# A change to a kernel

A Trainium2 kernel in raw Bass. Each change is traced through the code before it is run; then its result is given, and at the end why.

## The inputs

From the reference program:

~~~python
kernel_name = 'mk_seq_preln_d4_jaxref_r8_fb8ea1'
~~~

The reference program's inputs, by name, type and shape:

~~~text
L0_attn_x: float32 [4, 1024, 128]
L0_attn_W_Q: float32 [128, 128]
L0_attn_W_K: float32 [128, 128]
L0_attn_W_V: float32 [128, 128]
L0_attn_W_O: float32 [128, 128]
L0_ffn_w_gate: float32 [128, 8]
L0_ffn_w_expert: float32 [128, 128]
L0_ffn_b_expert: float32 [128]
L1_attn_qkv_w: float32 [3072, 128]
L1_attn_z_w: float32 [1024, 128]
L1_attn_b_w: float32 [8, 128]
L1_attn_a_w: float32 [8, 128]
L1_attn_conv_w: float32 [3072, 1, 4]
L1_attn_dt_bias: float32 [8]
L1_attn_A_log: float32 [8]
L1_attn_norm_w: float32 [128]
L1_attn_out_w: float32 [128, 1024]
L1_ffn_Wqkv: float32 [6, 128, 3072]
L1_ffn_q_scale: float32 [6, 64]
L1_ffn_k_scale: float32 [6, 64]
L1_ffn_Wo: float32 [6, 1024, 128]
L1_ffn_ln_g: float32 [6, 128]
L1_ffn_ln_b: float32 [6, 128]
L1_ffn_W1: float32 [6, 128, 682]
L1_ffn_b1: float32 [6, 682]
L1_ffn_W2: float32 [6, 341, 128]
L1_ffn_b2: float32 [6, 128]
L2_ffn_gate_w: float32 [8, 128]
L2_ffn_w1: float32 [8, 256, 128]
L2_ffn_w2: float32 [8, 128, 256]
L2_ffn_w3: float32 [8, 256, 128]
L3_attn_Wq: float32 [128, 128]
L3_attn_Wk: float32 [128, 128]
L3_attn_Wv: float32 [128, 128]
L3_attn_Wb: float32 [128, 4]
L3_attn_conv_q_w: float32 [128, 4]
L3_attn_conv_k_w: float32 [128, 4]
L3_attn_conv_v_w: float32 [128, 4]
L3_attn_local_w: float32 [128, 7]
L3_attn_mid_w: float32 [128, 25]
L3_attn_r_w1: float32 [184, 368]
L3_attn_r_b1: float32 [368]
L3_attn_r_w2: float32 [368, 16]
L3_attn_r_b2: float32 [16]
L3_attn_mix_w: float32 [4, 32]
L3_attn_onorm_w: float32 [32]
L3_attn_Wo: float32 [128, 128]
L3_ffn_router_w: float32 [8, 128]
L3_ffn_router_b: float32 [8]
L3_ffn_expert_w: float32 [8, 128, 128]
L3_ffn_expert_b: float32 [8, 128]
~~~

## The kernel

This version passes the check below. Parts that the changes do not touch are left out, as marked.

~~~python
from contextlib import ExitStack
import numpy as np
import concourse.bass as bass
from concourse import mybir
F32 = mybir.dt.float32
U32 = mybir.dt.uint32
ACT = mybir.ActivationFunctionType
ALU = mybir.AluOpType
AX = mybir.AxisListType
ds = bass.ds
P = 128
BATCH = 4
BLOCKS = 8
TILES = BATCH * BLOCKS
SEQ = BLOCKS * P
# ... lines 16 to 18 left out
class Stage:
# ... lines 20 to 26 left out
    def sb(self, name, shape, dt=F32):
        return self.ctx.enter_context(self.nc.sbuf_tensor(f"{self.name}_{name}", shape, dt))
    def ps(self, name, shape=(P, 512)):
        return self.ctx.enter_context(self.nc.psum_tensor(f"{self.name}_{name}", list(shape), F32))
    def sems(self, names):
        made = {n: self.ctx.enter_context(self.nc.semaphore(f"{self.name}_{n}")) for n in names.split()}
        nums = sorted(sem.num for sem in made.values())
        starts = [n for n in nums if n - 1 not in nums]
        ends = [n + 1 for n in nums if n + 1 not in nums]
        self.ranges = [range(a, b) for a, b in zip(starts, ends)]
        return made
    def end_step(self):
        for r in self.ranges:
            self.nc.gpsimd.sem_clear(r)
        self.nc.all_engine_barrier(sem_only=True)
# ... lines 42 to 47 left out
class Chain:
    def __init__(self, engine, sem):
        self.engine, self.sem, self.n = engine, sem, 0
    def __call__(self, ins):
        self.n += 1
        ins.then_inc(self.sem, 1)
        self.engine.wait_ge(self.sem, self.n)
def tile(X, i):
    return X[:, ds(i, 1), :].rearrange("p a d -> p (a d)")
# ... lines 57 to 63 left out
        with nc.Block(no_gpsimd_drain=True) as block:
            @block.sync
            def _(sp):
                sp.dma_start(X[:], x.rearrange("b (t p) d -> p (b t) d", p=P)).then_inc(s["loaded"], 16)
                sp.dma_start(c.all[:], consts).then_inc(s["loaded"], 16)
                sp.wait_ge(s["loaded"], 32)
# ... lines 70 to 79 left out
        with nc.Block(no_gpsimd_drain=True) as block:
# ... lines 81 to 121 left out
            def _(pe):
                for n in range(TILES // G):
                    pe.wait_ge(s["xn_ready"], n + 1)
                    if n >= 4:
                        pe.wait_ge(s["xnt_done"], n - 3)
                    for j in range(G):
                        last = pe.transpose(turned[:, n % 4, j * P:(j + 1) * P], XN[:, n * G + j, :], c.ident)
                    last.then_inc(s["turned_ready"], 1)
# ... lines 130 to 135 left out
        with nc.Block(no_gpsimd_drain=True) as block:
            @block.sync
            def _(sp):
                for n, (dst, src) in enumerate(pairs):
                    a, b = src.shape
                    sp.dma_start(raw[0:a, n, 0:b], src).then_inc(s["loaded"], 16)
            @block.tensor
            def _(pe):
                pe.wait_ge(s["loaded"], 16 * len(pairs))
                for n, (dst, src) in enumerate(pairs):
                    a, b = src.shape
                    if n >= 4:
                        pe.wait_ge(s["copied"], n - 3)
                    pe.transpose(turned[0:b, n % 4, 0:a], raw[0:a, n, 0:b], c.ident[0:a, 0:a]).then_inc(s["turned_ready"], 1)
            @block.vector
            def _(v):
                for n, (dst, src) in enumerate(pairs):
                    a, b = src.shape
                    v.wait_ge(s["turned_ready"], n + 1)
                    v.tensor_copy(dst, turned[0:b, n % 4, 0:a]).then_inc(s["copied"], 1)
                v.wait_ge(s["copied"], len(pairs))
# ... lines 157 to 159 left out
HG = 4
ROWS = P // HG
# ... lines 162 to 242 left out
                def _(sp):
                    sp.dma_start(slopes[:], alibi).then_inc(s["loaded"], 16)
                @block.gpsimd
                def _(g):
                    g.memset(Qtok[:], 0.0).then_inc(s["q_zeroed"], 1)
                    g.wait_ge(s["q_zeroed"], 1)
                    g.memset(Qtok[:, :, :, :, SLOPE_ROW:SLOPE_ROW + 1], 1.0).then_inc(s["q_zeroed"], 1)
                    g.memset(Qtok[:, :, :, :, MAX_ROW:MAX_ROW + 1], HEADROOM).then_inc(s["q_zeroed"], 1)
                    g.wait_ge(s["q_zeroed"], 3)
# ... lines 252 to 266 left out
def causal_heads(nc, st, X, XNT, c, WT, WOT, Qtok, Ktok, Vaug, pv):
# ... lines 268 to 271 left out
    E = st.sb("E", [P, 3, HG, 512])
# ... lines 273 to 288 left out
    with nc.Block(no_gpsimd_drain=True) as block:
        @block.tensor
        def _(pe):
# ... lines 292 to 331 left out
            def score(n, r, half):
                o = take_slot(("score", n, r, half))
                for t, k, w, at in SCORE_ROUNDS[r]:
                    for i in range(2):
                        j = 2 * half + i
                        rows = slice(j * ROWS, (j + 1) * ROWS)
# ... lines 338 to 340 left out
            def again(n, r, half):
                for j in WEIGH_HEADS[half]:
                    o = take_ring(("weigh", n, r, j))
                    rows = slice(j * ROWS, (j + 1) * ROWS)
# ... lines 345 to 348 left out
            def weigh(n, r):
# ... lines 350 to 429 left out
        def _(a):
# ... lines 431 to 444 left out
            def exps(n, r):
# ... lines 446 to 500 left out
        def _(v):
# ... lines 502 to 509 left out
            def row_max(n, r, half):
# ... lines 511 to 514 left out
                diag = [at + w - P for t, k, w, at in pieces if k == t // 4]
# ... lines 516 to 542 left out
            def add_output(b, k):
                key = ("out", b, k)
                v.wait_ge(s["ring_full"], plan.ring[key] + 1)
                mine = X[:, b * BLOCKS + 4 * k:b * BLOCKS + 4 * k + 4, :]
# ... lines 547 to 579 left out
        at = st.sb("at", [P, TILES, 8], U32)
# ... lines 581 to 587 left out
        with nc.Block(no_gpsimd_drain=True) as block:
            @block.sync
            def _(sp):
                sp.dma_start(wg[:], w_gate).then_inc(s["loaded"], 16)
                sp.dma_start(we[:], w_expert).then_inc(s["loaded"], 16)
                sp.dma_start(bias[:], b_expert.rearrange("(a d) -> a d", a=1)).then_inc(s["loaded"], 16)
                sp.wait_ge(s["loaded"], 48)
            @block.scalar
            def _(a):
                a.wait_ge(s["shifted"], 1)
                a.activation(ex[:], ex[:], ACT.Exp).then_inc(s["exps"], 1)
# ... lines 599 to 662 left out
TAPS = 4
RMS_EPS = 1e-6
LEVELS = [1, 2, 4, 8, 16, 32, 64]
def l1_gates_stage(nc, XNT, c, a_b_wT, rows, g_all, beta_all):
    H = HEADS1
# ... lines 668 to 674 left out
        with nc.Block(no_gpsimd_drain=True) as block:
            @block.tensor
            def _(pe):
                pe.matmul(flat(pr[:]), c.ones[0:1, :], rows, start=True, stop=True).then_inc(s["rows_ps"], 1)
                for j in range(TILES):
                    last = pe.matmul(ab[:, j, :], XNT[:, j * P:(j + 1) * P], a_b_wT, start=True, stop=True)
                last.then_inc(s["ab_ps"], 1)
# ... lines 682 to 709 left out
                v.tensor_tensor(g_all[:], relu[:], bc[:, :, H:].broadcast_to(full), ALU.mult).then_inc(s["done"], 1)
                v.wait_ge(s["done"], 1)
        st.end_step()
def l1_attention_stage(nc, X, XNT, c, d):
    H = HEADS1
    xnt4 = XNT[:].rearrange("p (b s) -> p b s", b=BATCH)
    with Stage(nc, "a1") as outer:
# ... lines 717 to 720 left out
        rows = outer.sb("rows", [1, 2 * H])
# ... lines 722 to 727 left out
                def _(sp):
                    sp.dma_start(rows[:, 0:H], d["L1_attn_dt_bias"].rearrange("(a d) -> a d", a=1)).then_inc(s["loaded"], 16)
                    sp.dma_start(rows[:, H:2 * H], d["L1_attn_A_log"].rearrange("(a d) -> a d", a=1)).then_inc(s["loaded"], 16)
                    sp.dma_start(half_norm[:, 0:1], d["L1_attn_norm_w"].rearrange("(d a) -> d a", a=1)).then_inc(s["loaded"], 16)
                    sp.dma_start(small[:], d["const_small_masks"]).then_inc(s["loaded"], 16)
                    sp.wait_ge(s["loaded"], 64)
                @block.vector
                def _(v):
                    v.wait_ge(s["loaded"], 64)
                    v.tensor_scalar(half_norm[:, 1:2], half_norm[:, 0:1], 0.5, None, ALU.mult).then_inc(s["done"], 1)
                    v.wait_ge(s["done"], 1)
# ... lines 739 to 743 left out
        S = outer.sb("S", [P, G, P])
# ... lines 745 to 748 left out
        xs = outer.sb("xs", [P, 2, G, P + TAPS - 1])
# ... lines 750 to 756 left out
                def _(pe):
                    for n, m in enumerate((c.upto, c.after, c.ones)):
                        last = pe.matmul(sums[:, n, 0:TILES * H], m, flat(g_all[:]), start=True, stop=True)
                    last.then_inc(s["sums_ps"], 1)
                @block.scalar
                def _(a):
                    a.wait_ge(s["sums_ps"], 1)
                    a.activation(decays[:].rearrange("p n t h -> p n (t h)"), sums[:, :, 0:TILES * H],
                                 ACT.Exp).then_inc(s["decays_ready"], 1)
                    a.wait_ge(s["decays_ready"], 1)
                @block.vector
                def _(v):
                    v.memset(XT[:], 0.0)
                    v.memset(T64[:], 0.0)
                    v.memset(S[:], 0.0)
                    v.memset(hist[:, :, :, 0:TAPS - 1], 0.0)
                    v.tensor_scalar(nb_all[:], beta_all[:], -1.0, None, ALU.mult)
                    v.memset(eps[:], RMS_EPS).then_inc(s["zeroed"], 1)
                    v.wait_ge(s["zeroed"], 1)
# ... lines 776 to 779 left out
SMALL = 5
# ... lines 781 to 783 left out
def delta_chunk_steps(nc, st, X, xnt4, c, d, w, raw_w, taps, half_norm, S, hist, g_all, beta_all, nb_all, XT, T64, xs, eps,
# ... lines 785 to 788 left out
    ga, E, sb, Eincl, Estrict = (st.sb(n, four) for n in ("ga", "E", "sb", "Eincl", "Estrict"))
# ... lines 790 to 814 left out
    with nc.Block(no_gpsimd_drain=True) as block:
# ... lines 816 to 1022 left out
        def _(a):
            def keep_weights(n, part):
# ... lines 1025 to 1027 left out
                if part == 0:
# ... lines 1029 to 1031 left out
                    for i in reversed(range(TAPS)):
                        last = a.activation(raw_w[:, 2 if i == 0 else 4 + i, :], raw_w[:, 2, :], ACT.Copy,
                                            scale=taps[:, n % 2, 2, i:i + 1])
# ... lines 1035 to 1128 left out
                        g.tensor_copy(xs[:, j % 2, :, T0:], xnt4[:, :, 0:P]).then_inc(s["xs_ready"], 1)
                    else:
                        g.tensor_copy(xs[:, j % 2], xnt4[:, :, at - T0:at + P]).then_inc(s["xs_ready"], 1)
# ... lines 1132 to 1165 left out
        def _(v):
            chain = Chain(v, s["chain"])
            ident = small[:, SMALL:SMALL + 1, :].broadcast_to(tiny)
            for step in range(steps):
# ... lines 1170 to 1224 left out
                if e is not None:
                    v.wait_ge(s["out_ps"], e + 1)
                    mine = X[:].rearrange("p (b t) d -> p b t d", b=G)[:, :, e % BLOCKS, :]
                    v.tensor_tensor(mine, bank[4][:], mine, ALU.add).then_inc(s["added"], 1)
# ... lines 1229 to 1283 left out
HDW = 64
# ... lines 1285 to 1287 left out
HALFW = P // 2
# ... lines 1289 to 1296 left out
        last = g.tensor_tensor(scaled[:, 2 * n], rope[:, 2 * n], qks[:, n:n + 1, :].broadcast_to([P, BLOCKS + 1, HDW]), ALU.mult)
# ... lines 1298 to 1302 left out
def l1_ffn_stage(nc, X, padded, XNT, c, d):
    Y = padded[:, 1:TILES + 1, :]
# ... lines 1305 to 1320 left out
                def _(sp):
                    sp.dma_start(rope[:], d["const_rope"]).then_inc(s["loaded"], 16)
                    sp.dma_start(band[:], d["const_band"]).then_inc(s["loaded"], 16)
                    sp.dma_start(shifts[:], d["const_shifts"]).then_inc(s["loaded"], 16)
                    sp.dma_start(has_prev[:], d["const_has_prev"]).then_inc(s["loaded"], 16)
                    sp.wait_ge(s["loaded"], 64)
# ... lines 1327 to 1354 left out
                def _(sp):
                    loads = attention_loads(0)
                    for dst, src in loads:
                        sp.dma_start(dst, src).then_inc(s["loaded"], 16)
                    sp.wait_ge(s["loaded"], 16 * len(loads))
                @block.gpsimd
                def _(g):
                    g.wait_ge(s["loaded"], 16 * len(attention_loads(0)))
                    scale_rotation(g, scaled, rope, qks).then_inc(s["scaled_ready"], 1)
                    g.wait_ge(s["scaled_ready"], 1)
# ... lines 1365 to 1375 left out
            s = st.sems("added")
            with nc.Block(no_gpsimd_drain=True) as block:
                @block.vector
                def _(v):
                    v.tensor_tensor(X[:], X[:], Y, ALU.add).then_inc(s["added"], 1)
                    v.wait_ge(s["added"], 1)
            st.end_step()
def window_attention_steps(nc, st, Y, XNT, c, scaled, band, has_prev, shifts, wqkv, wo, loads):
    H, A, W = HEADSW, HEADSW // 2, P // WINDOW
# ... lines 1385 to 1393 left out
    norm = st.sb("norm", [P, 2, H])
    rnorm = st.sb("rnorm", [P, 2, H])
# ... lines 1396 to 1399 left out
    smax, total, rtotal = (st.sb(n, [P, H]) for n in ("smax", "total", "rtotal"))
# ... lines 1401 to 1428 left out
    def pipeline_step(block, k, turn_in=None, project=None, score=None, attend=None):
# ... lines 1430 to 1432 left out
        def before(engine, name, each=1):
# ... lines 1434 to 1451 left out
        def _(g):
# ... lines 1453 to 1462 left out
            if project is not None:
                for n, (part_in, summed, rnorm_in, done) in enumerate((("k_part", "k_sum", "k_rnorm", "k_rot"),
# ... lines 1465 to 1470 left out
                    g.tensor_tensor(rot[:, at], rot[:, at], spread(rnorm[:, at, :], HDW), ALU.mult).then_inc(s[done], 1)
# ... lines 1472 to 1483 left out
        def _(a):
            def square(n, ready, done):
                now(a, ready)
                a.activation(sq[:, n].rearrange("p h d -> p (h d)"), two_banks(front, bank[n]),
                             ACT.Square).then_inc(s[done], 1)
            def root(n, ready, done):
                now(a, ready)
                a.activation(norm[:, n, :], norm[:, n, :], ACT.Sqrt).then_inc(s[done], 1)
            if attend is not None:
# ... lines 1493 to 1495 left out
                a.activation(flat(pc[:]), flat(sc[:]), ACT.Exp, scale=QK_SCALE).then_inc(s["probs_ready"], 1)
# ... lines 1497 to 1501 left out
            if attend is not None:
                now(a, "pT_ps")
                before(a, "o_ps")
                a.activation(flat(pT[:]), two_banks(back, 0), ACT.Copy).then_inc(s["pT_ready"], 1)
            if turn_in is not None:
                now(a, "xsT_ps")
                before(a, "v_ps")
                a.activation(xsT[:, u, :], back[:, 1, 0:P], ACT.Copy).then_inc(s["xsT_ready"], 1)
            if project is not None:
                now(a, "v_ps")
                before(a, "v_moved", 16 * MOVES)
                a.activation(v_all[:, w, :], two_banks(front, bank[K]), ACT.Copy).then_inc(s["v_ready"], 1)
# ... lines 1514 to 1516 left out
                a.activation(kT[:, w, :, WINDOW:KEYS],
                             front[:, bank[K]:bank[K] + 2, :].rearrange("p k (h n) -> p (k h) n", n=P),
                             ACT.Copy).then_inc(s["kT_ready"], 1)
            if attend is not None:
                now(a, "oT_ps")
                a.activation(flat(oT[:]), two_banks(back, 0), ACT.Copy).then_inc(s["oT_ready"], 1)
# ... lines 1523 to 1526 left out
            if project is not None:
                now(a, "qT_ps")
                a.activation(qT[:, w], front[:, bank[Q]:bank[Q] + 2, :].rearrange("p k (h n) -> p (k h) n", n=P),
                             ACT.Copy).then_inc(s["qT_ready"], 1)
        @block.tensor
        def _(pe):
            def product(n, first, done, slot):
# ... lines 1534 to 1536 left out
                last.then_inc(s[done], 1)
            def turn(n, first, done):
# ... lines 1539 to 1541 left out
                last.then_inc(s[done], 1)
# ... lines 1543 to 1616 left out
        def _(v):
            def rotate(n, ready, turned, done):
# ... lines 1619 to 1631 left out
                last.then_inc(s[done], 1)
            def invert(n, root_in, done):
                now(v, root_in)
                v.tensor_tensor(norm[:, n, :], norm[:, n, :], least[:], ALU.max).then_inc(s[done], 1)
                v.wait_ge(s[done], 2 * project + 1)
                v.reciprocal(rnorm[:, n, :], norm[:, n, :]).then_inc(s[done], 1)
            def square_sums(n, norm_in, used):
                before(v, used, 2)
                v.tensor_reduce(norm[:, n, :], sq[:, n], AX.X, ALU.add).then_inc(s[norm_in], 1)
            def add_out(n):
                mine = Y[:, ds(n + 1, 1), :].rearrange("p a d -> p (a d)")
                v.wait_ge(s["out_ps"], n + 1)
                v.tensor_tensor(mine, back[:, 0, 0:P], mine, ALU.add).then_inc(s["added"], 1)
# ... lines 1645 to 1650 left out
            if attend is not None:
                now(v, "probs_ready")
                v.tensor_reduce(total[:], pc[:], AX.X, ALU.add).then_inc(s["total_in"], 1)
                now(v, "total_in")
                v.reciprocal(rtotal[:], total[:]).then_inc(s["total_ready"], 1)
# ... lines 1656 to 1659 left out
            if attend is not None:
                now(v, "o_ps")
                now(v, "total_ready")
                v.tensor_tensor(by_parity(o[:]), back[:].rearrange("p k (a d) -> p k a d", d=HDW),
                                rtotal[:].rearrange("p (a k) -> p k a", k=2).unsqueeze(3).broadcast_to([P, 2, A, HDW]),
                                ALU.mult).then_inc(s["o_ready"], 1)
            if project is not None:
                invert(Q, "q_root", "q_rnorm")
            if score is not None:
# ... lines 1669 to 1671 left out
                v.tensor_tensor(by_parity(sc[:]), scored[:].rearrange("p k (a x) -> p k a x", x=LOOK),
                                band[:, ds(score % BLOCKS, 1), :].unsqueeze(1).broadcast_to([P, 2, A, LOOK]),
                                ALU.add).then_inc(s["sc_ready"], 1)
                now(v, "sc_ready")
                v.tensor_reduce(smax[:], sc[:], AX.X, ALU.max).then_inc(s["max_ready"], 1)
            if attend == TILES - 1:
                add_out(attend)
                v.wait_ge(s["added"], TILES)
    with nc.Block(no_gpsimd_drain=True) as block:
        @block.sync
        def _(sp):
            for dst, src in loads:
                sp.dma_start(dst, src).then_inc(s["units_loaded"], 16)
            sp.wait_ge(s["zeroed"], 3)
        @block.gpsimd
        def _(g):
            for buffer in (y[:, 1], kT[:, 0, :, 0:WINDOW], v_all[:, 1]):
                last = g.memset(buffer, 0.0).then_inc(s["zeroed"], 1)
        @block.vector
        def _(v):
            v.memset(least[:], 1e-12)
            v.memset(Y[:, 0:1, :], 0.0)
            v.memset(Y[:, TILES + 1:TILES + 3, :], 0.0)
            v.memset(primed[:], 0.0).then_inc(s["pads_zeroed"], 1)
            v.wait_ge(s["pads_zeroed"], 1)
        @block.scalar
        def _(a):
            a.wait_ge(s["pads_zeroed"], 1)
        @block.tensor
        def _(pe):
            pe.wait_ge(s["zeroed"], 3)
# ... lines 1703 to 1708 left out
        def _(sp):
            sp.wait_ge(s["units_loaded"], 16 * len(loads))
    st.end_step()
def geglu_steps(nc, st, Y, c, shifts, w1, w2, b1, gb, loads, scaled, rope, qks):
# ... lines 1713 to 1722 left out
    s = st.sems("ones_set shifted stats_done aggr_done var_ready std_ready rstd_done xn_ready xn_ps xnT_ready a_ps g_ps "
                "gate_ready hid_ready out_ps added "
                "next_loaded next_scaled")
    with nc.Block(no_gpsimd_drain=True) as block:
        @block.sync
        def _(sp):
            for dst, src in loads:
                sp.dma_start(dst, src).then_inc(s["next_loaded"], 16)
            if loads:
                sp.wait_ge(s["next_loaded"], 16 * len(loads))
        def tiles_of(i):
            return slice(i * G, (i + 1) * G)
        @block.gpsimd
        def _(g):
            g.memset(hid[:, :, 2, :], 1.0).then_inc(s["ones_set"], 1)
            g.wait_ge(s["ones_set"], 1)
            if loads:
                g.wait_ge(s["next_loaded"], 16 * len(loads))
                scale_rotation(g, scaled, rope, qks).then_inc(s["next_scaled"], 1)
                g.wait_ge(s["next_scaled"], 1)
        @block.scalar
        def _(a):
            def root(i):
                a.wait_ge(s["var_ready"], i + 1)
                a.activation(std[:], var[:], ACT.Sqrt).then_inc(s["std_ready"], 1)
# ... lines 1748 to 1754 left out
            def keep_turned(i):
                a.wait_ge(s["xn_ps"], i + 1)
                a.activation(xnT[:, i % 2, :], xnp[:], ACT.Identity, scale=gb[:, 0:1],
# ... lines 1758 to 1768 left out
        def _(pe):
            def shift(i):
# ... lines 1771 to 1773 left out
                rows = xf[:, :, HALFW:P]
                pe.matmul(rows, shifts[:, 0, :], Y[:, tiles_of(i), HALFW:P], start=True, stop=False)
                if i % PER_BATCH == 0:
                    pe.matmul(rows[:, 1:G, :], shifts[:, 1, :], Y[:, t0:t0 + G - 1, HALFW:P], start=False, stop=True)
                else:
                    pe.matmul(rows, shifts[:, 1, :], Y[:, t0 - 1:t0 + G - 1, HALFW:P], start=False, stop=True)
                pe.matmul(xf[:, :, 0:HALFW], c.ident, Y[:, tiles_of(i), 0:HALFW], start=True,
                          stop=True).then_inc(s["shifted"], 1)
            def turn(i):
# ... lines 1783 to 1785 left out
                for j in range(G):
                    last = pe.transpose(xnp[:, j * P:(j + 1) * P], xn[:, j, :], c.ident)
# ... lines 1788 to 1798 left out
            def narrow(i, js):
                pe.wait_ge(s["hid_ready"], 3 * i + 3)
                if i >= 2:
                    pe.wait_ge(s["added"], i - 1)
# ... lines 1803 to 1812 left out
            pe.wait_ge(s["ones_set"], 1)
# ... lines 1814 to 1828 left out
        def _(v):
# ... lines 1830 to 1840 left out
            def normalize(i):
                v.wait_ge(s["std_ready"], i + 1)
                v.reciprocal(rstd[:], std[:]).then_inc(s["rstd_done"], 1)
# ... lines 1844 to 1850 left out
            def multiply(i, n):
                k0, k1 = PIECES[n]
                m = 3 * i + n
                if m == 2:
                    v.wait_ge(s["ones_set"], 1)
# ... lines 1856 to 1860 left out
                                       scalar=b1[0:k1 - k0, 0, n:n + 1], in1=gate[0:k1 - k0, n, :],
                                       op0=ALU.add, op1=ALU.mult).then_inc(s["hid_ready"], 1)
            def accumulate(i):
                v.wait_ge(s["out_ps"], i + 1)
                v.tensor_tensor(Y[:, tiles_of(i), :], outp[:, i % 2], Y[:, tiles_of(i), :], ALU.add).then_inc(s["added"], 1)
            measure(0)
            normalize(0)
            for i in range(GROUPS):
                if i + 1 < GROUPS:
                    measure(i + 1)
                multiply(i, 0)
                if i + 1 < GROUPS:
                    normalize(i + 1)
                multiply(i, 1)
                multiply(i, 2)
                if i >= 1:
                    accumulate(i - 1)
            accumulate(GROUPS - 1)
            v.wait_ge(s["added"], GROUPS)
    st.end_step()
# ... lines 1881 to 1972 stand in the diff
    with Stage(nc, "f2") as outer:
        gT = outer.sb("gT", [P, EXPERTS])
        w1T = outer.sb("w1T", [P, EXPERTS, WIDTH2])
        w3T = outer.sb("w3T", [P, EXPERTS, WIDTH2])
        w2T = outer.sb("w2T", [P, EXPERTS, 2, P])
        for n, pairs in enumerate((
            [(gT[:], gate_w)] + [(w1T[:, e, k * P:(k + 1) * P], w1[e, k * P:(k + 1) * P, :])
                                 for e in range(EXPERTS) for k in range(2)],
            [(w3T[:, e, k * P:(k + 1) * P], w3[e, k * P:(k + 1) * P, :]) for e in range(EXPERTS) for k in range(2)],
            [(w2T[:, e, k, :], w2[e, :, k * P:(k + 1) * P]) for e in range(EXPERTS) for k in range(2)],
        )):
            load_turned(nc, f"f2w{n}", pairs, c)
        with Stage(nc, "f2s") as st:
            full = [P, TILES, EXPERTS]
            NG = TILES // G
            lg, size, gap, first, second, rest = (st.sb(n, full) for n in ("lg", "size", "gap", "first", "second", "rest"))
            ex1, ex2, lim1, lim2 = (st.sb(n, full) for n in ("ex1", "ex2", "lim1", "lim2"))
            weight = st.sb("weight", full)
            top = st.sb("top", [P, TILES, 8])
            at = st.sb("at", [P, TILES, 8], U32)
# ... lines 1993 to 2001 left out
            s = st.sems("logits_ready shifted1 exps h1_ready h3_ready th_ready act_ready y_ready y_used chain")
            work = [(g, e) for g in range(NG) for e in range(EXPERTS)]
            with nc.Block(no_gpsimd_drain=True) as block:
                @block.scalar
                def _(a):
                    a.wait_ge(s["shifted1"], 1)
                    a.activation(ex1[:], ex1[:], ACT.Exp)
                    a.activation(ex2[:], ex2[:], ACT.Exp).then_inc(s["exps"], 1)
                    for n in range(2 * len(work)):
# ... lines 2011 to 2013 left out
                        a.activation(th[:, n % 2, :], h1[:, n % 2, :], ACT.Tanh, scale=0.5).then_inc(s["th_ready"], 1)
                @block.tensor
                def _(pe):
# ... lines 2017 to 2029 left out
                    for i, (g, e) in enumerate(work):
                        xs = XNT[:, g * G * P:(g + 1) * G * P]
                        for k in range(2):
# ... lines 2033 to 2035 left out
                            pe.matmul(h1[:, n % 2, :], w1T[:, e, k * P:(k + 1) * P], xs, start=True,
                                      stop=True).then_inc(s["h1_ready"], 1)
                            pe.matmul(h3[:, n % 2, :], w3T[:, e, k * P:(k + 1) * P], xs, start=True,
# ... lines 2039 to 2043 left out
                def _(v):
                    step = Chain(v, s["chain"])
# ... lines 2046 to 2072 left out
                    v.wait_ge(s["exps"], 1)
                    v.tensor_tensor(ex1[:], ex1[:], lim1[:], ALU.mult)
                    step(v.tensor_tensor(ex2[:], ex2[:], lim2[:], ALU.mult))
                    v.tensor_reduce(total[:, 0, :], ex1[:], AX.X, ALU.add)
                    step(v.tensor_reduce(total[:, 1, :], ex2[:], AX.X, ALU.add))
                    step(v.reciprocal(mult[:], total[:]))
# ... lines 2079 to 2109 left out
            st.end_step()
# ... lines 2111 to 2113 left out
PATHS = 4
# ... lines 2115 to 2119 left out
def l3_attention_stage(nc, X, XN, XNT, c, d):
    with Stage(nc, "a3") as outer:
        outs = outer.sb("outs", [P, TILES, PATHS, P])
        with Stage(nc, "a3x") as st:
            l3_paths_stage(nc, st, XN, XNT, c, d, outs)
# ... lines 2125 to 2127 left out
CHUNKS3 = SEQ // CHUNK3
PER = P // CHUNK3
def l3_paths_stage(nc, outer, XN, XNT, c, d, outs):
# ... lines 2131 to 2136 left out
    qk = outer.sb("qk", [P, 2, BATCH, SEQ])
    bp, nbp = (outer.sb(n, [P, BATCH, CHUNKS3]) for n in ("bp", "nbp"))
    rnq = outer.sb("rnq", [P, BATCH, BLOCKS, HEADS3])
    k_tok = XN.rearrange("p (c u) (b d) -> p c (u b) d", u=1, b=BATCH)
    with Stage(nc, "a3w") as st:
        s = st.sems("loaded scaled")
        with nc.Block(no_gpsimd_drain=True) as block:
            @block.sync
            def _(sp):
                loads = [(proj[:, n, :], d[f"L3_attn_W{w}"]) for n, w in enumerate("qkv")]
                loads += [(taps[:, n, :], d[f"L3_attn_conv_{w}_w"]) for n, w in enumerate("qkv")]
                loads += [(wb[:], d["L3_attn_Wb"]), (wide_taps[:, 0:LOCAL], d["L3_attn_local_w"]),
                          (wide_taps[:, LOCAL:], d["L3_attn_mid_w"]), (small[:], d["const_small_masks"])]
                for dst, src in loads:
                    sp.dma_start(dst, src).then_inc(s["loaded"], 16)
                sp.wait_ge(s["loaded"], 16 * len(loads))
            @block.vector
            def _(v):
                for i, mask in enumerate((c.strict, c.upto)):
                    for h in range(HEADS3):
                        v.tensor_copy(within[quarter(h), i, 0, :], mask[quarter(h), quarter(h)])
                v.wait_ge(s["loaded"], 160)
                v.tensor_scalar(taps[:], taps[:], 0.5, None, ALU.mult).then_inc(s["scaled"], 1)
                v.wait_ge(s["scaled"], 1)
        st.end_step()
    with Stage(nc, "a3p") as st:
        raw = st.sb("raw", [P, 3, TAPS - 1 + SEQ])
        act = st.sb("act", [P, 3, SEQ])
        vh = st.sb("vh", [P, MID - 1 + SEQ])
        lm = st.sb("lm", [P, SEQ])
        for b in range(BATCH):
# ... lines 2168 to 2171 left out
def l3_paths_steps(nc, st, XNT, c, b, proj, wb, taps, wide_taps, raw, act, qk, vh, lm, bp, nbp, rnq, k_tok, outs):
    rawp = st.ps("rawp", (P, 3, SEQ))
    mid = st.ps("mid", (P, SEQ))
# ... lines 2175 to 2177 left out
    s = st.sems("raw_ready raw_copied conv_ready th_ready silu_ready sq_ready small_ps tanh_ready sums_ready "
                "roots_ready ktok_ps ktok_kept vtok_ps vtok_kept path_ps path_kept path_ready chain")
    mine = slice(b * BLOCKS, (b + 1) * BLOCKS)
    QS, KS, BS = (slice(n * CHUNKS3, (n + 1) * CHUNKS3) for n in range(3))
    def by_tile(ap):
        return ap.rearrange("p (t n) -> p t n", n=P)
    with nc.Block(no_gpsimd_drain=True) as block:
# ... lines 2185 to 2231 left out
        def _(a):
            for n in range(3):
                a.wait_ge(s["raw_ready"], n + 1)
                a.activation(raw[:, n, TAPS - 1:], rawp[:, n, :], ACT.Copy).then_inc(s["raw_copied"], 1)
# ... lines 2236 to 2240 left out
            for n in range(2):
                a.wait_ge(s["silu_ready"], n + 1)
                a.activation(act[:, n, :], qk[:, n, b, :], ACT.Square).then_inc(s["sq_ready"], 1)
            a.wait_ge(s["ktok_ps"], 1)
            a.activation(k_tok[:, :, b, :], rawp[:, 0].rearrange("p (n e) -> p n e", e=CHUNK3),
                         ACT.Copy).then_inc(s["ktok_kept"], 1)
            a.wait_ge(s["small_ps"], 1)
            a.activation(tb[:], rawp[:, 2, BS], ACT.Tanh, scale=0.5).then_inc(s["tanh_ready"], 1)
            a.wait_ge(s["sums_ready"], 1)
            a.activation(root[:], ss[:], ACT.Sqrt).then_inc(s["roots_ready"], 1)
            mean = rnq[:, b].rearrange("p t h -> p (t h)")
            a.activation(mean, mean, ACT.Sqrt).then_inc(s["roots_ready"], 1)
            a.wait_ge(s["path_ps"], 1)
            a.activation(outs[:, mine, 3, :], by_tile(rawp[:, 1]), ACT.Copy).then_inc(s["path_kept"], 1)
            a.wait_ge(s["path_ps"], 2)
            a.activation(outs[:, mine, 0, :], by_tile(rawp[:, 2]), ACT.Copy).then_inc(s["path_kept"], 1)
            a.wait_ge(s["path_ps"], 3)
            a.activation(outs[:, mine, 1, :], by_tile(mid[:]), ACT.Copy).then_inc(s["path_kept"], 1)
# ... lines 2259 to 2305 left out
def l3_chunk_steps(nc, st, c, small, within, qk, bp, nbp, rnq, k_tok, outs):
    H = HEADS3
# ... lines 2308 to 2310 left out
    sb, N, T, Zt = (st.sb(n, tiny) for n in ("sb", "N", "T", "Zt"))
    lev = st.sb("lev", [P, SMALL] + tiny[1:])
    AT, XT = (st.sb(n, [P, 2] + tiny[1:]) for n in ("AT", "XT"))
    S, R, u = (st.sb(n, [P, BATCH, 32]) for n in ("S", "R", "u"))
# ... lines 2315 to 2318 left out
    s = st.sems("gq_ps sb_ready N_ready lev_ready zt_ps zt_ready T_ready x_ps X_ready AT_ready k_ps R_ready u_ps u_ready s_ps "
# ... lines 2320 to 2324 left out
    with nc.Block(no_gpsimd_drain=True) as block:
        @block.tensor
        def _(pe):
# ... lines 2328 to 2337 left out
            for step in range(steps):
# ... lines 2339 to 2376 left out
                def learn(n):
# ... lines 2378 to 2382 left out
                    each(ms, per_batch(sps), lambda p, m: k_tok[p, k, m % BATCH, :], per_batch(u)).then_inc(s["s_ps"], 1)
# ... lines 2384 to 2386 left out
                if q is not None:
                    if q >= 1:
                        pe.wait_ge(s["AT_ready"], q)
                    each(every, lambda p, m: gq[p, m, :, :], chan(1, q),
                         lambda p, m: qk[p, :, m % BATCH, tokens(q, m)]).then_inc(s["gq_ps"], 1)
# ... lines 2392 to 2436 left out
        def _(v):
            ident = small[:, SMALL:SMALL + 1, :].broadcast_to(tiny)
# ... lines 2439 to 2441 left out
            for step in range(steps):
# ... lines 2443 to 2457 left out
                def weigh(n):
                    if r is None:
                        return
                    k = PER * r + n
                    v.wait_ge(s["u_ps"], k + 1)
                    if n >= 1:
                        v.wait_ge(s["s_ps"], k)
                    v.tensor_tensor(u[:], ups[:], bp[:, :, k:k + 1].broadcast_to([P, BATCH, 32]),
                                    ALU.mult).then_inc(s["u_ready"], 1)
# ... lines 2467 to 2506 left out
def l3_router_stage(nc, outer, X, XNT, c, d, outs):
# ... lines 2508 to 2515 left out
    row = outer.sb("row", [1, P])
# ... lines 2517 to 2520 left out
    with Stage(nc, "a3v") as st:
        pr = st.ps("pr", (P, P))
        s = st.sems("loaded row_ps done")
        with nc.Block(no_gpsimd_drain=True) as block:
# ... lines 2525 to 2539 left out
            def _(pe):
                pe.wait_ge(s["loaded"], 16 * 13)
                pe.matmul(pr[:], c.ones[0:1, :], row[:], start=True, stop=True).then_inc(s["row_ps"], 1)
            @block.vector
            def _(v):
# ... lines 2545 to 2549 left out
                for n, (k0, k1) in enumerate(HC):
                    rows = min(k1, HIDDEN3) - k0
# ... lines 2552 to 2555 left out
    with Stage(nc, "a3s") as st:
        sq4 = st.sb("sq4", [P, G, PATHS, P])
        prod = st.sb("prod", [P, G, NP, P])
        mean, square, dev = (st.sb(n, [P, G, PATHS, HEADS3]) for n in ("mean", "square", "dev"))
# ... lines 2560 to 2579 left out
        with nc.Block(no_gpsimd_drain=True) as block:
# ... lines 2581 to 2635 left out
            def _(a):
                def squares(g):
# ... lines 2638 to 2715 left out
                    v.tensor_tensor(at, outp[:], at, ALU.add).then_inc(s["added"], 1)
# ... lines 2717 to 2778 left out
                    v.tensor_tensor(mw[:], mw[:], spread(r1[:], HD3), ALU.mult).then_inc(s["out_ready"], 1)
# ... lines 2780 to 2796 left out
                def _(sp):
                    sp.dma_start(rb[:], router_b.rearrange("(a d) -> a d", a=1)).then_inc(s["loaded"], 16)
                    sp.wait_ge(s["zeroed"], 1)
                    for k in range(G):
                        sp.dma_start(eb[k * CH:k * CH + EXPERTS, k, :], expert_b).then_inc(s["loaded"], 16)
                    sp.wait_ge(s["loaded"], 16 * (G + 1))
                @block.vector
                def _(v):
                    v.memset(eb[:], 0.0).then_inc(s["zeroed"], 1)
                    v.memset(choice[:], 0.0)
# ... lines 2807 to 2811 left out
            at = st.sb("at", [P, TILES, 8], U32)
# ... lines 2813 to 2864 left out
                def _(a):
                    a.wait_ge(s["shifted"], 1)
                    a.activation(ex[:], ex[:], ACT.Exp).then_inc(s["exps"], 1)
                    for n in range(2):
                        a.wait_ge(s["ct_ps"], n + 1)
                        a.activation(turned[:, n * G:(n + 1) * G, :], ctp[:], ACT.Copy).then_inc(s["ct_kept"], 1)
                    a.wait_ge(s["ct_kept"], 2)
# ... lines 2872 to 2898 left out
                        v.tensor_tensor(at_g, sums[:, g % 2], at_g, ALU.add).then_inc(s["added"], 1)
# ... lines 2900 to 2913 left out
def build(nc, d, out, stages):
    with ExitStack() as ctx:
        def sb(name, shape):
            return ctx.enter_context(nc.sbuf_tensor(name, shape, F32))
        X = sb("X", [P, TILES, P])
# ... lines 2919 to 2921 left out
        for k, stage in enumerate(SUBLAYERS):
            if k in stages:
                with ExitStack() as inner:
                    padded = inner.enter_context(nc.sbuf_tensor(f"XN{k}", [P, TILES + 3, P], F32))
                    XN = padded[:, 1:TILES + 1, :]
                    XNT = inner.enter_context(nc.sbuf_tensor(f"XNT{k}", [P, TILES * P], F32))
# ... lines 2928 to 2933 left out
                def _(sp):
                    sp.dma_start(out.rearrange("b (t p) d -> p (b t) d", p=P), X[:]).then_inc(s["stored"], 16)
                    sp.wait_ge(s["stored"], 16)
# ... lines 2937 to 2955 left out
def more_constants():
    j, i = np.arange(P)[:, None], np.arange(P)[None, :]
    masks = [(j // (2 * n) == i // (2 * n)) & (j // n % 2 == 0) & (i // n % 2 == 1) for n in LEVELS]
    row, col = np.arange(P)[:, None], np.arange(P)[:, None] // 32 * 32 + np.arange(32)[None, :]
# ... lines 2960 to 2965 left out
    scale = ((half + 0.4 * HDW) / (1.4 * HDW)).astype(np.float64)[None, :] ** power[:, None]
# ... lines 2967 to 2984 left out
def constants():
    i = np.arange(P)
    row, col = i[:, None], i[None, :]
    squares = {
# ... lines 2989 to 3018 left out
~~~

## The check

Each version is built for the chip and then run in the instruction-level simulator with its race detector on. The run must end, and the outputs must be finite and agree with the reference within bounds. A version can fail by a data race, a semaphore race, a deadlock, NaN or inf, wrong values, a read of memory that it has not written, or a refusal by the build. The simulator fills memory that was never written with NaN and refuses most reads of bytes that still belong to an earlier tile.

## Change 1, to the kernel above

~~~diff
--- before.py
+++ after.py
@@ -1881,92 +1881,156 @@
 COS_EPS = 1e-8
 def l2_attention_stage(nc, X, XN, XNT, c):
     with Stage(nc, "a2") as st:
-        xs = st.sb("xs", [P, SEQ])
-        xv = st.sb("xv", [P, BLOCKS, P + 1])
-        squares = st.sb("squares", [P, BLOCKS, P])
-        norm2, norm, rnorm, rtotal = (st.sb(n, [P, BLOCKS]) for n in ("norm2", "norm", "rnorm", "rtotal"))
+        xv = st.sb("xv", [P, TILES, P + 1])
+        squares = st.sb("squares", [P, BATCH - 1, BLOCKS, P])
+        norm2, norm, rnorm = (st.sb(n, [P, TILES]) for n in ("norm2", "norm", "rnorm"))
+        rtotal = st.sb("rtotal", [P, 2])
         diag = st.sb("diag", [P, BLOCKS, P])
-        rrow = st.sb("rrow", [P, SEQ])
+        rrow = st.sb("rrow", [P, 2, SEQ])
         scale = st.sb("scale", [P, 2, SEQ])
         sim = st.sb("sim", [P, 2, SEQ])
-        E = st.sb("E", [P, BLOCKS, SEQ])
-        mean = st.sb("mean", [P, 2, P])
-        wide = st.ps("wide", (P, 2, SEQ))
+        E = st.sb("E", [P, 2, BLOCKS, SEQ])
+        dots = st.ps("dots", (P, 2, SEQ))
+        rows = st.ps("rows", (P, SEQ))
         out = st.ps("out", (P, 2, 512))
-        s = st.sems("xs_ready xv_ready norm2_ready norm_ready diag_ready row_ready rrow_done dots_ready sim_ready "
-                    "exps out_ready out_used added ones_set chain")
-        with nc.Fori(0, BATCH) as b:
-            with nc.Block(no_gpsimd_drain=True) as block:
-                @block.scalar
-                def _(a):
-                    a.activation(xs[:], XNT[:, ds(b * SEQ, SEQ)], ACT.Copy).then_inc(s["xs_ready"], 1)
-                    a.wait_ge(s["norm2_ready"], 1)
-                    a.activation(norm[:], norm2[:], ACT.Sqrt).then_inc(s["norm_ready"], 1)
-                    a.wait_ge(s["row_ready"], 1)
-                    a.activation(rrow[:], wide[:, 0, :], ACT.Copy).then_inc(s["rrow_done"], 1)
+        s = st.sems("ones_set xv_ready squared base_ready own_squares norm2_first norm2_rest norm_first norm_rest rnorm_ready "
+                    "diag_ready row_ready rrow_ready scale_ready dots_ready sim_ready exps out_ready rtotal_ready added")
+        LAST = BATCH - 1
+        def of_batch(buf, b):
+            return buf[:, b * BLOCKS:(b + 1) * BLOCKS]
+        with nc.Block(no_gpsimd_drain=True) as block:
+            @block.gpsimd
+            def _(g):
+                g.memset(xv[:, :, P:P + 1], 1.0).then_inc(s["ones_set"], 1)
+                g.tensor_copy(xv[:, 0:BLOCKS, 0:P], XN[:, 0:BLOCKS, :]).then_inc(s["xv_ready"], 1)
+                for b in range(1, LAST):
+                    g.tensor_tensor(squares[:, b], of_batch(XN, b), of_batch(XN, b), ALU.mult).then_inc(s["squared"], 1)
+                for b in range(BATCH):
+                    if b >= 1:
+                        g.tensor_copy(xv[:, b * BLOCKS:(b + 1) * BLOCKS, 0:P], of_batch(XN, b)).then_inc(s["xv_ready"], 1)
+                    g.tensor_tensor(of_batch(X, b), of_batch(X, b), of_batch(XN, b), ALU.add).then_inc(s["base_ready"], 1)
+                g.wait_ge(s["base_ready"], BATCH)
+                g.wait_ge(s["xv_ready"], BATCH)
+            @block.scalar
+            def _(a):
+                def row(b):
+                    a.wait_ge(s["row_ready"], b + 1)
+                    if b >= 2:
+                        a.wait_ge(s["scale_ready"], (b - 1) * BLOCKS)
+                    a.activation(rrow[:, b % 2, :], rows[:], ACT.Copy).then_inc(s["rrow_ready"], 1)
+                for t in range(LAST * BLOCKS, TILES):
+                    last = a.activation(squares[:, 0, t % BLOCKS, :], XN[:, t, :], ACT.Square, accum_out=norm2[:, t:t + 1])
+                last.then_inc(s["own_squares"], 1)
+                a.wait_ge(s["norm2_first"], 1)
+                a.activation(of_batch(norm, 0), of_batch(norm2, 0), ACT.Sqrt).then_inc(s["norm_first"], 1)
+                a.wait_ge(s["norm2_rest"], LAST - 1)
+                a.wait_ge(s["own_squares"], 1)
+                a.activation(norm[:, BLOCKS:], norm2[:, BLOCKS:], ACT.Sqrt).then_inc(s["norm_rest"], 1)
+                row(0)
+                for b in range(BATCH):
                     for t in range(BLOCKS):
-                        a.wait_ge(s["sim_ready"], t + 1)
-                        a.activation(E[:, t, :], sim[:, t % 2, :], ACT.Exp).then_inc(s["exps"], 1)
-                @block.gpsimd
-                def _(g):
-                    g.memset(xv[:, :, P:P + 1], 1.0)
-                    g.tensor_copy(xv[:, :, 0:P], XN[:, ds(b * BLOCKS, BLOCKS), :]).then_inc(s["xv_ready"], 1)
-                @block.vector
-                def _(v):
-                    step = Chain(v, s["chain"])
-                    v.wait_ge(s["xv_ready"], 1)
-                    step(v.tensor_tensor(squares[:], xv[:, :, 0:P], xv[:, :, 0:P], ALU.mult))
-                    v.tensor_reduce(norm2[:], squares[:], AX.X, ALU.add).then_inc(s["norm2_ready"], 1)
-                    v.wait_ge(s["norm_ready"], 1)
-                    step(v.tensor_scalar(norm[:], norm[:], 1e-30, None, ALU.max))
-                    step(v.reciprocal(rnorm[:], norm[:]))
+                        n = b * BLOCKS + t
+                        a.wait_ge(s["sim_ready"], n + 1)
+                        if b >= 2:
+                            a.wait_ge(s["out_ready"], (b - 1) * BLOCKS)
+                        a.activation(E[:, b % 2, t, :], sim[:, n % 2, :], ACT.Exp).then_inc(s["exps"], 1)
+                        if t == ROW_SLOT and b < LAST:
+                            row(b + 1)
+            @block.vector
+            def _(v):
+                def invert(r, done, at):
+                    v.wait_ge(s[done], 1)
+                    v.tensor_scalar(norm[:, r], norm[:, r], 1e-30, None, ALU.max).then_inc(s["rnorm_ready"], 1)
+                    v.wait_ge(s["rnorm_ready"], at + 1)
+                    v.reciprocal(rnorm[:, r], norm[:, r]).then_inc(s["rnorm_ready"], 1)
+                    v.wait_ge(s["rnorm_ready"], at + 2)
+                def diagonals(b):
+                    if b >= 1:
+                        v.wait_ge(s["row_ready"], b)
                     for t in range(BLOCKS):
-                        last = v.tensor_scalar(diag[:, t, :], c.ident, rnorm[:, t:t + 1], None, ALU.mult)
+                        n = b * BLOCKS + t
+                        last = v.tensor_scalar(diag[:, t, :], c.ident, rnorm[:, n:n + 1], None, ALU.mult)
                     last.then_inc(s["diag_ready"], 1)
-                    v.wait_ge(s["rrow_done"], 1)
+                def finish(n):
+                    v.wait_ge(s["out_ready"], n + 1)
+                    v.reciprocal(rtotal[:, n % 2:n % 2 + 1], out[:, n % 2, P:P + 1]).then_inc(s["rtotal_ready"], 1)
+                    v.wait_ge(s["rtotal_ready"], n + 1)
+                    v.wait_ge(s["base_ready"], n // BLOCKS + 1)
+                    v.scalar_tensor_tensor(out=X[:, n, :], in0=out[:, n % 2, 0:P], scalar=rtotal[:, n % 2:n % 2 + 1],
+                                           in1=X[:, n, :], op0=ALU.mult, op1=ALU.add).then_inc(s["added"], 1)
+                v.tensor_tensor(diag[:], XN[:, 0:BLOCKS, :], XN[:, 0:BLOCKS, :], ALU.mult).then_inc(s["norm2_first"], 1)
+                v.wait_ge(s["norm2_first"], 1)
+                v.tensor_reduce(of_batch(norm2, 0), diag[:], AX.X, ALU.add).then_inc(s["norm2_first"], 1)
+                invert(slice(0, BLOCKS), "norm_first", 0)
+                diagonals(0)
+                for b in range(1, LAST):
+                    v.wait_ge(s["squared"], b)
+                    v.tensor_reduce(of_batch(norm2, b), squares[:, b], AX.X, ALU.add).then_inc(s["norm2_rest"], 1)
+                for b in range(BATCH):
                     for t in range(BLOCKS):
-                        step(v.tensor_scalar(scale[:, t % 2, :], rrow[:], rnorm[:, t:t + 1], 1.0 / COS_EPS,
-                                             ALU.mult, ALU.min))
-                        v.wait_ge(s["dots_ready"], t + 1)
-                        if t >= 2:
-                            v.wait_ge(s["exps"], t - 1)
-                        v.tensor_tensor(sim[:, t % 2, :], wide[:, (t + 1) % 2, :], scale[:, t % 2, :],
+                        n = b * BLOCKS + t
+                        if n > BLOCKS:
+                            finish(n - BLOCKS - 1)
+                        v.wait_ge(s["rrow_ready"], b + 1)
+                        v.tensor_scalar(scale[:, n % 2, :], rrow[:, b % 2, :], rnorm[:, n:n + 1], 1.0 / COS_EPS,
+                                        ALU.mult, ALU.min).then_inc(s["scale_ready"], 1)
+                        v.wait_ge(s["scale_ready"], n + 1)
+                        v.wait_ge(s["dots_ready"], n + 1)
+                        if n >= 2:
+                            v.wait_ge(s["exps"], n - 1)
+                        v.tensor_tensor(sim[:, n % 2, :], dots[:, n % 2, :], scale[:, n % 2, :],
                                         ALU.mult).then_inc(s["sim_ready"], 1)
+                        if n == 0:
+                            invert(slice(BLOCKS, TILES), "norm_rest", 2)
+                        if t == DIAG_SLOT and b < LAST:
+                            diagonals(b + 1)
+                for n in range(TILES - BLOCKS - 1, TILES):
+                    finish(n)
+                v.wait_ge(s["added"], TILES)
+            @block.tensor
+            def _(pe):
+                def row(b):
+                    pe.wait_ge(s["diag_ready"], b + 1)
+                    if b >= 1:
+                        pe.wait_ge(s["rrow_ready"], b)
+                    for k in range(2):
+                        last = pe.matmul(rows[:, k * 512:(k + 1) * 512], c.ones,
+                                         diag[:, 4 * k:4 * k + 4, :].rearrange("p t n -> p (t n)"), start=True, stop=True)
+                    last.then_inc(s["row_ready"], 1)
+                def similar(n):
+                    b, t = n // BLOCKS, n % BLOCKS
+                    mine = XNT[:, b * SEQ:(b + 1) * SEQ]
+                    if n >= 2:
+                        pe.wait_ge(s["sim_ready"], n - 1)
+                    for k in range(2):
+                        last = pe.matmul(dots[:, n % 2, k * 512:(k + 1) * 512], mine[:, t * P:(t + 1) * P],
+                                         mine[:, k * 512:(k + 1) * 512], start=True, stop=True)
+                    last.then_inc(s["dots_ready"], 1)
+                def weigh(n):
+                    b, t = n // BLOCKS, n % BLOCKS
+                    if t == 0:
+                        pe.wait_ge(s["exps"], (b + 1) * BLOCKS)
+                        pe.wait_ge(s["xv_ready"], b + 1)
+                    if n >= 2:
+                        pe.wait_ge(s["added"], n - 1)
+                    for k in range(BLOCKS):
+                        last = pe.matmul(out[:, n % 2, 0:P + 1], E[:, b % 2, k, t * P:(t + 1) * P], xv[:, b * BLOCKS + k, :],
+                                         start=(k == 0), stop=(k == BLOCKS - 1))
+                    last.then_inc(s["out_ready"], 1)
+                pe.wait_ge(s["ones_set"], 1)
+                row(0)
+                for b in range(BATCH):
                     for t in range(BLOCKS):
-                        v.wait_ge(s["out_ready"], t + 1)
-                        step(v.reciprocal(rtotal[:, t:t + 1], out[:, t % 2, P:P + 1]))
-                        v.scalar_tensor_tensor(out=mean[:, t % 2, :], in0=out[:, t % 2, 0:P],
-                                               scalar=rtotal[:, t:t + 1], in1=xv[:, t, 0:P],
-                                               op0=ALU.mult, op1=ALU.add).then_inc(s["out_used"], 1)
-                        v.wait_ge(s["out_used"], t + 1)
-                        v.tensor_tensor(tile(X, b * BLOCKS + t), mean[:, t % 2, :], tile(X, b * BLOCKS + t),
-                                        ALU.add).then_inc(s["added"], 1)
-                    v.wait_ge(s["added"], BLOCKS)
-                @block.tensor
-                def _(pe):
-                    pe.wait_ge(s["diag_ready"], 1)
-                    for t in range(BLOCKS):
-                        last = pe.matmul(wide[:, 0, t * P:(t + 1) * P], c.ones, diag[:, t, :], start=True, stop=True)
-                    last.then_inc(s["row_ready"], 1)
-                    pe.wait_ge(s["xs_ready"], 1)
-                    for t in range(BLOCKS):
-                        if t == 1:
-                            pe.wait_ge(s["rrow_done"], 1)
-                        if t >= 2:
-                            pe.wait_ge(s["sim_ready"], t - 1)
-                        for k in range(2):
-                            last = pe.matmul(wide[:, (t + 1) % 2, k * 512:(k + 1) * 512], xs[:, t * P:(t + 1) * P],
-                                             xs[:, k * 512:(k + 1) * 512], start=True, stop=True)
-                        last.then_inc(s["dots_ready"], 1)
-                    pe.wait_ge(s["exps"], BLOCKS)
-                    for t in range(BLOCKS):
-                        if t >= 2:
-                            pe.wait_ge(s["out_used"], t - 1)
-                        for k in range(BLOCKS):
-                            last = pe.matmul(out[:, t % 2, 0:P + 1], E[:, k, t * P:(t + 1) * P], xv[:, k, :],
-                                             start=(k == 0), stop=(k == BLOCKS - 1))
-                        last.then_inc(s["out_ready"], 1)
-            st.end_step()
+                        similar(b * BLOCKS + t)
+                        if b >= 1:
+                            weigh((b - 1) * BLOCKS + t)
+                        if t == ROW_SLOT and b < LAST:
+                            row(b + 1)
+                for t in range(BLOCKS):
+                    weigh(LAST * BLOCKS + t)
+        st.end_step()
+DIAG_SLOT = 3
+ROW_SLOT = 5
 JITTER = 0.01
 WIDTH2 = 256
 def l2_ffn_stage(nc, X, XNT, c, gate_w, w1, w2, w3):
~~~

### Trace

1. Diff in order.
 - Buffers: `xs` and `mean` go. `xv` and the norm buffers grow to TILES. `squares` holds three batches; `rtotal`, `rrow` and `E` are double-buffered.
 - PSUM: `dots` (4 banks), `rows` (2) and `out` (2) replace `wide` and `out`.
 - Semaphores: twenty new names. The `nc.Fori` with its per-batch `end_step` becomes one unrolled block.
 - GpSimd: fills `xv`, `squares[:, 1]` and `squares[:, 2]`, and adds XN into X.
 - Scalar: squares of batch 3 with `accum_out`, two Sqrts, `row` copies, Exps.
 - Vector: batch 0 squares in `diag`, reduces, `invert`, `diagonals`, scale and sim, `finish`.
 - Tensor: `row`, `similar`, `weigh`.
 - Module constants `DIAG_SLOT = 3` and `ROW_SLOT = 5`.

2. Space. Per partition: `xv` 16512 bytes, `squares` 12288, `diag` 4096, `rrow`, `scale` and `sim` 8192 each, `E` 65536, small ones under 500, so about 123 KB. X, padded XN and XNT add about 50 KB, well below the limit that the Trainium skill's SBUF page gives (about 208 KiB). PSUM: 8 + 4 + 4 = 16 KiB, exactly eight banks. Each matmul writes 512 or 129 fp32 columns, within one bank. Any outer PSUM tensor would stand in lines left out.

3. GpSimd operands. All are SBUF: `xv`, XN, X, `squares`. The ones column P and columns 0:P are disjoint, so the memset needs no wait before the copy. X in place: `base_ready` reaches b+1 after batch b. Does `finish` add to X too early? `v.wait_ge(s["base_ready"], n // BLOCKS + 1)` gives 1 for n = 0..7 and 4 for n = 24..31, which closes it. PE meets `ones_set` 1 first and `xv_ready` b+1 at t = 0.

4. Batch 0 norms, Vector side:
 `v.tensor_tensor(diag[:], XN[:, 0:BLOCKS, :], ...).then_inc(s["norm2_first"], 1)` brings the count to 1 when the squares are in `diag`.
 `v.wait_ge(s["norm2_first"], 1)` orders the reduce after it.
 `v.tensor_reduce(of_batch(norm2, 0), diag[:], ...).then_inc(s["norm2_first"], 1)` brings the count to 2 when `norm2[:, 0:8]` is written.

5. Batch 0 norms, Scalar side: `a.wait_ge(s["norm2_first"], 1)` followed by `a.activation(of_batch(norm, 0), of_batch(norm2, 0), ACT.Sqrt)`. Which increment lets the Sqrt go? The first, whose meaning is only that `diag` holds the squares. The value that covers the reduce is 2. Could another line order the Sqrt after the reduce? Before it Scalar has eight Square activations writing `norm2[:, 24:32]` and incrementing `own_squares`; none waits on Vector. The wait on `norm2_rest` 2 would cover the reduce, being later on Vector's queue, but it stands after this Sqrt. `ones_set`, `squared` and `base_ready` are not waited on by Scalar at all. Nothing orders the reduce's write of `norm2[:, 0:8]` before Scalar's read of it. The architecture page of the Trainium skill states that engines synchronise only through semaphores, so this pair is open.

6. Could timing hide it? Vector's squares and reduce each cover 1024 fp32 elements, so roughly a microsecond each. Scalar runs eight 128-element activations first. On some schedules the reduce has ended by then, so the data may come out right; otherwise the Sqrt reads bytes that the reduce has not yet written. The missing order exists on every schedule, and the race detector looks for order.

7. Rest of the norms. `norm2_rest` rises to 2 after b = 1 and 2, and `a.wait_ge(s["norm2_rest"], LAST - 1)` asks for 2. Columns 24..31 come from Scalar's own accumulations, with `own_squares` 1 waited on. The second Sqrt is therefore ordered. `invert` asks for `rnorm_ready` 1 and 2, then 3 and 4, matching its own four increments.

8. Row path. `diagonals(0)` sets `diag_ready` 1, PE `row(0)` sets `row_ready` 1, and Scalar copies `rows` and sets `rrow_ready` 1. For b = 1, Vector waits `row_ready` 1 before rewriting `diag` after t = 3; PE waits `diag_ready` 2 and `rrow_ready` 1 after t = 5. For b = 2, Scalar waits `scale_ready` 8 before rewriting `rrow[:, 0]`, last read by scale 7. This holds.

9. Main loop, first trips and middle. n = 0: scale 0, dots 0, sim 0. n = 2: `exps` 1 frees `sim[:, 0]`, and PE waits `sim_ready` 1 for `dots[:, 0]`. At n = 8 PE issues `similar(8)` and then `weigh(0)`, which waits `exps` 8. Vector at n = 9 runs `finish(0)`, needing `out_ready` 1. `weigh(2)` needs `added` 1, given at n = 9. Is there a cycle? `finish(k-2)` at n = k+7 precedes `weigh(k)`, issued after `similar(k+8)`, whose need is `sim_ready` k+7, so n = k+6 must be done. No cycle appears.

10. E and the tail. Exp n = 16 waits `out_ready` 8, so `weigh(7)` has read `E[:, 0]`. The last trip, n = 31, runs `finish(22)`; then 23 to 31 follow, and `added` ends at 32. `weigh(31)` waits `added` 30. The two halves of `out` lie in different banks, and each Vector read follows its `out_ready`.

11. Weighing. Space, loop counts and slot reuse hold. The one fault is the wait on `norm2_first` at 1 where the reduce gives 2. It is met at the start of the stage, before any Exp. A read of `norm2` before the reduce has written it would need an unlucky timing, while the unordered write and read is there on every schedule. The forecast is a data race on `norm2[:, 0:8]` between Vector's reduce and Scalar's Sqrt.

Verdict before the run: it fails with a data race (chance of passing: 4 in 100).

### Result

The version failed with a data race.

~~~text
RaceCondition: Single-core race (core 0)
READ(a2_norm2) without proper synchronization with prior op WRITE(a2_norm2) which is DVE instruction #8349, but this READ is only synchronized with DVE instructions through #8348.
Prior Instruction I-60847 : DVE TensorReduce wait:S[a2_norm2_first]>=1 out=[dt.float32@a2_norm2_set:[[32, 128], [1, 8]]] in=[dt.float32@a2_diag_set:[[1024, 128], [128, 8], [1, 128]]] op=AluOpType.add axis=AxisListType.X  update:S[a2_norm2_first]++1
Current Instruction I-60749 : ACT Activation wait:S[a2_norm2_first]>=1 out=[dt.float32@a2_norm_set:[[32, 128], [1, 8]]] in=[dt.float32@a2_norm2_set:[[32, 128], [1, 8]], 0, 1, 0] func=ActivationFunctionType.Sqrt  update:S[a2_norm_first]++1
~~~

## Trying a fix

Step 5 found this: the READ is the Sqrt I-60749 on `a2_norm2`, synchronised through DVE #8348, the squares; the prior WRITE is the TensorReduce I-60847, DVE #8349. Scalar's wait on `norm2_first` needs 2. The other printed waits of the change show no such slip.

~~~diff
--- before.py
+++ after.py
@@ -1922,5 +1922,5 @@
                     last = a.activation(squares[:, 0, t % BLOCKS, :], XN[:, t, :], ACT.Square, accum_out=norm2[:, t:t + 1])
                 last.then_inc(s["own_squares"], 1)
-                a.wait_ge(s["norm2_first"], 1)
+                a.wait_ge(s["norm2_first"], 2)
                 a.activation(of_batch(norm, 0), of_batch(norm2, 0), ACT.Sqrt).then_inc(s["norm_first"], 1)
                 a.wait_ge(s["norm2_rest"], LAST - 1)
~~~

Vector raises `norm2_first` twice, at the squares and at the reduce, so 2 is reachable and covers the write of `norm2[:, 0:8]`. Vector needs nothing from Scalar before that reduce, so no cycle arises. Vector's own wait stays at 1, and the second increment is ordered after it. No buffer grows. The remaining risk is a second fault hidden so far, such as in the `accum_out` squares or the long main loop; the recount found none. Chance of passing: 92 in 100.

The patched version passed the check.

The run confirms that a wait on 2 clears the race and that no second fault stopped this check; the patched version was not run on a chip. The patch cures the fault: Scalar now waits for the reduce's own increment. It takes back no part of the change. The printed lines show no other place to mend.

## Why change 1 failed

A count of `norm2_first` vouches for the instruction whose completion brings it about and for what is ordered before that completion, but not for a later write, so a reader on another engine has to wait for the count of the write that it needs or for something ordered after that write. The rule follows from the code's counts and from the Trainium skill's architecture overview: engines run in parallel and are ordered only through semaphores.

Before the change, `norm2_ready` was raised once, by the reduce itself, so `a.wait_ge(s["norm2_ready"], 1)` already covered the write.

On a chip the Sqrt could read stale `norm2` bytes and give wrong row norms for batch 0; this was not run.

The trace in hindsight. The forecast was right, and by the real cause. Step 5 decided it, and it holds.

Step 1 is false in "twenty new names": the list has twenty names, of which nine stood in the old list and eleven are new; nothing later rests on it.

The trace named no second fault, and the pass of the patched version agrees with that in the simulator. Step 6 on timing is not settled by the result.

To carry over. When several instructions of one engine raise the same semaphore, check that a wait on another engine asks for at least the count that the needed write brings about, unless another wait already orders that write before the reader.
